# A change to a kernel

A Trainium2 kernel in Tile for eight cores. Each change is traced through the code before it is run; then its result is given, and at the end why.

## The reference

~~~python
import numpy as np
import jax
import jax.numpy as jnp
def _softmax(x, axis=-1):
    return jax.nn.softmax(x, axis=axis)
def _gelu(x):
    return jax.nn.gelu(x, approximate=True)
def _silu(x):
    return jax.nn.silu(x)
def _sigmoid(x):
    return jax.nn.sigmoid(x)
def _layernorm(x, axis=-1, eps=1e-05):
    m = jnp.mean(x, axis=axis, keepdims=True)
    v = jnp.var(x, axis=axis, keepdims=True)
    return (x - m) / jnp.sqrt(v + eps)
def _scatter_add(tgt, idx, src, axis=0):
    return tgt.at[idx].add(src)
def _segment_sum(src, seg, n):
    return jax.ops.segment_sum(src, seg, n)
kernel_name = 'mk_rec_standalone_d1_rec_r8_53cfa7'
def setup_float32(seed: int=0):
    np.random.seed(seed)
    _w = jnp.asarray
    def _rec_inputs():
        import jax
        import jax.numpy as jnp
        _rk = jax.random.key(0)
        r_x = -0.000392918 + 0.999932 * jax.random.normal(jax.random.fold_in(_rk, 1), (2048, 32, 64), jnp.float32)
        return r_x
    r_x = _rec_inputs()
    def _L0_rec_setup():
        import jax, jax.numpy as jnp
        import numpy as np
        BATCH = 1024
        NUM_FIELDS = 32
        EMBED_DIM = 64
        NUM_IX = NUM_FIELDS * (NUM_FIELDS - 1) // 2
        key = jax.random.key(0)
        kx, kk = jax.random.split(key)
        x = jax.random.normal(kx, (BATCH, NUM_FIELDS, EMBED_DIM), dtype=jnp.float32)
        fan = EMBED_DIM + EMBED_DIM
        limit = float(np.sqrt(6.0 / fan))
        kernel = jax.random.uniform(kk, (EMBED_DIM, NUM_IX, EMBED_DIM), dtype=jnp.float32, minval=-limit, maxval=limit)
        return {'x': x, 'kernel': kernel}
    _L0_rec_all = _L0_rec_setup()
    _L0_rec_in = {k: v for k, v in _L0_rec_all.items() if k in ('kernel',)}
    del _L0_rec_all
    return {'r_x': r_x, 'L0_rec_kernel': _L0_rec_in['kernel']}
def reference_float32(r_x, L0_rec_kernel):
    import jax
    import jax.numpy as jnp
    def _L0_rec_ref(x, kernel):
        import jax, jax.numpy as jnp
        import numpy as np
        BATCH = 1024
        NUM_FIELDS = 32
        EMBED_DIM = 64
        NUM_IX = NUM_FIELDS * (NUM_FIELDS - 1) // 2
        num_fields = x.shape[1]
        row, col = np.triu_indices(num_fields, k=1)
        p = x[:, row]
        q = x[:, col]
        out = jnp.einsum('bni,oni,bno->bn', p, kernel, q)
        return out
    y = _L0_rec_ref(r_x, L0_rec_kernel)
    return y
_drawn_inputs = setup_float32
def setup_float32(seed=0):
    import zlib
    import numpy as np
    out = dict(_drawn_inputs(seed))
    spreads = {}
    factors = {}
    for name, (base, spread) in spreads.items():
        noise = np.random.default_rng([zlib.crc32(name.encode()), seed]).standard_normal(out[name].shape)
        drawn = base * np.exp(spread * noise) if base else spread * noise
        out[name] = jnp.asarray(drawn.astype(out[name].dtype))
    for name, factor in factors.items():
        out[name] = (out[name] * factor).astype(out[name].dtype)
    return out
def setup_inputs():
    return {k: jnp.asarray(v).astype(jnp.bfloat16) for k, v in setup_float32(0).items()}
def reference(**inputs):
    out = reference_float32(**{k: v.astype(jnp.float32) for k, v in inputs.items()})
    return jax.tree.map(lambda v: v.astype(jnp.bfloat16), out)
~~~

## The kernel

This version passes the check below.

~~~python
import ml_dtypes
import numpy as np
import concourse.bass as bass
import concourse.tile as tile
from concourse import mybir
from concourse.masks import make_identity
from concourse.replica_groups import get_cc_xor_peer_info
F, E, B = 32, 64, 256
NIX = F * (F - 1) // 2
BF = mybir.dt.bfloat16
FP = mybir.dt.float32
MUL = mybir.AluOpType.mult
ET = mybir.EngineType
CHUNKS = [(13, 12, 14, 15, 11, 10, 9, 8), (3, 2, 1, 0), (5, 4), (7, 6)]
XP = ((0, 8), (8, 12), (12, 14), (14, 16))
HEAD = [[(13, 1), (13, 2)], [(12, 2), (12, 3)], [(12, 1), (14, 1)]]
XD_WAIT = {4: 12000, 8: 8100}
def n0(r):
    return r * (F - 1) - r * (r - 1) // 2
def nof(r, c):
    return n0(r) + c - r - 1
def input_shard_spec():
    return {"r_x": (("core_a", "core_b", "hbm"), None, None)}
class Group:
    def __init__(self, ci):
        self.ci = ci
        self.cells = {}
        self.diag = False
COLS = [sum(61 - 4 * k for k in c) for c in CHUNKS]
def plan_chunk(ci, ks):
    klo, khi = min(ks), max(ks)
    last = ci == len(CHUNKS) - 1
    def group(tiles):
        g = Group(ci)
        for jj, (k, j) in enumerate(tiles):
            for h in range(2):
                g.cells[(h, jj)] = ("p", k, 2 * k + 2 * j + h)
        return g
    head = [[group(t)] for t in HEAD] if ci == 0 else []
    quads, lones, twos, ones = [], [], [], []
    for k in ks[4:] if ci == 0 else ks:
        t = [(k, j) for j in range(1, 16 - k)]
        while len(t) >= 4:
            quads.append([group(t[0:2]), group(t[2:4])])
            t = t[4:]
        if len(t) >= 2:
            twos.append(t[:2])
            t = t[2:]
        ones += t
        if len(twos) == 2:
            lo, hi = sorted(twos)
            twos = []
            quads.append([group([lo[0], hi[0]]), group([lo[1], hi[1]])])
    lones += [group(t) for t in twos]
    ones.sort(key=lambda t: ks.index(t[0]))
    lones += [group(sorted(ones[i:i + 2])) for i in range(0, len(ones), 2)]
    g = Group(ci)
    g.diag = True
    for i, d in enumerate(range(klo // 2, khi // 2 + 1)):
        g.cells[(i // 2, i % 2)] = ("d", d, None)
    lones.insert(0 if last else len(lones), g)
    items = head + quads + [[q] for q in lones]
    groups = [q for it in items for q in it]
    nlo, nhi = n0(2 * klo), n0(2 * khi + 2)
    slots, perm, s = {}, {}, 0
    for g in groups:
        for j in range(2):
            for h in range(2):
                it = g.cells.get((h, j))
                if it is None:
                    continue
                slots[it] = s
                for p in range(2):
                    if it[0] == "p":
                        n = nof(2 * it[1] + p, it[2])
                    else:
                        n = nof(4 * it[1] + 2 * p, 4 * it[1] + 2 * p + 1)
                    perm[(p, (s % 2) * 64 + s // 2)] = n - nlo
                s += 1
    assert s <= 128
    return groups, slots, s, perm, nlo, nhi, items
class Planner:
    PA, PD, AD, AP, DP = 190, 190, 140, 30, 60
    GUARD, WINDOW, GAPS, LONE = 200, 400, (), ()
    def __init__(self, items, free, xa_ready, k_ready, trs, last_direct):
        groups = [g for it in items for g in it]
        for i, g in enumerate(groups):
            g.i = i
        self.items = [[g.i for g in it] for it in items]
        self.cur = []
        self.units, self.unit_of = [], {}
        self.groups, self.xa, self.kr, self.trs, self.xd = groups, dict(xa_ready), k_ready, list(trs), {}
        self.last_direct = last_direct
        self.free = dict(free)
        self.plan = []
        self.tps = [free["pe"], free["pe"]]
        self.tpd = free["pe"]
        self.next = 0
        self.act_q, self.dve_s, self.dve_d, self.red_q = [], [], [], []
        self.dve_hi, self.act_hi, self.pe_hi = [], [], []
        self.left = {}
        for g in groups:
            self.left[g.ci] = self.left.get(g.ci, 0) + 1
        self.mults = dict(self.left)
        self.acc_free = {0: 0.0}
        self.half = None
        self.since = 0
        self.gaps = list(self.GAPS)
        self.gap = self.gaps.pop(0) if self.gaps else 2
        self.end = 0
    def need(self, g):
        t = 0.0
        for it in g.cells.values():
            if it[0] == "p":
                t = max(t, self.xa.get(it[2] // 2, 1e9), self.kr.get(it[1], 0))
            else:
                t = max(t, self.xa.get(2 * it[1], 1e9), self.xa.get(2 * it[1] + 1, 1e9))
        return t
    def partner(self, gi):
        t = 0.0
        for it in self.groups[gi].cells.values():
            t = max(t, self.xa.get(it[1], 1e9) if it[0] == "p" else self.xd.get(it[1], 1e9))
        return t
    def candidates(self):
        c = []
        pe, act, dve = self.free["pe"], self.free["act"], self.free["dve"]
        if self.cur or self.items:
            g = self.groups[self.cur[0] if self.cur else self.items[0][0]]
            t = max(pe, self.need(g))
            if self.tps:
                c.append((max(t, min(self.tps)), 0, "mm_s", None))
            busy = any(n > 0 and self.mults[ci] == 0 for ci, n in self.left.items()) or self.pe_hi
            if self.tpd is not None and not busy and self.next <= self.last_direct and self.since >= self.gap:
                i = self.pick(max(pe, self.tpd))
                if i is not None:
                    t = max(pe, self.tpd, self.need(self.groups[self.items[i][0]]))
                    if not (self.trs and self.trs[0][0] < t + 900) and (not self.tps or min(self.tps) >= t + self.GUARD):
                        c.append((t, 2, "mm_d", i))
        if self.trs and self.tpd is not None:
            c.append((max(pe, self.tpd, self.trs[0][0]), 1, "tr", None))
        if self.pe_hi and (self.tpd is not None):
            c.append((max(pe, self.tpd, self.pe_hi[0][0]), 1, "perm", None))
        for i, (t, g) in enumerate(self.red_q):
            ci = self.groups[g].ci
            if ci in self.acc_free:
                c.append((max(pe, t, self.acc_free[ci]), 3, "red", i))
        if self.act_hi:
            c.append((max(act, self.act_hi[0][0]), 0, "acc", None))
        if self.act_q:
            c.append((max(act, self.act_q[0][0]), 1, "copy", None))
        if self.dve_hi:
            c.append((max(dve, self.dve_hi[0][0]), 0, "hi", None))
        if self.dve_s:
            c.append((max(dve, self.dve_s[0][0], self.partner(self.units[self.dve_s[0][1]][0])), 1, "mul_s", None))
        if self.half is not None:
            c.append((dve, 3, "mul_rest", None))
        if self.dve_d:
            t = max(dve, self.dve_d[0][0], self.partner(self.dve_d[0][1]))
            pair = self.free["pool"] <= t and (self.half is not None or self.ready(t))
            if not pair and self.free["pool"] <= t and self.dve_s and self.dve_s[0][0] < t + self.WINDOW:
                t = max(t, self.dve_s[0][0])
                pair = True
            c.append((t, 0.5 if pair else 2, "mul_d", None))
        return c
    def run(self):
        while True:
            c = [e for e in self.candidates() if e[0] < 1e8]
            if not c:
                assert not self.items and not self.cur and not any(self.left.values())
                return sorted(self.plan, key=lambda e: e[0])
            t, _, op, arg = min(c, key=lambda e: (e[0], e[1], e[3] or 0))
            getattr(self, op)(t, arg)
    def put(self, t, eng, dur, *what):
        self.free[eng] = t + dur
        self.plan.append((t, *what))
        self.end = max(self.end, t + dur)
        return t + dur
    def n(self, g):
        return len(self.groups[g].cells) / 4
    def pick(self, t):
        ci = self.groups[self.cur[0] if self.cur else self.items[0][0]].ci
        same = [i for i, it in enumerate(self.items) if self.groups[it[0]].ci == ci]
        for i in same:
            if len(self.items[i]) == 1 and max(self.need(self.groups[self.items[i][0]]), self.partner(self.items[i][0])) <= t:
                return i
        return same[0] if same else None
    def mm_s(self, t, _):
        if not self.cur:
            self.cur = self.items.pop(0)
            if self.cur[0] in self.LONE and len(self.cur) == 2:
                self.items.insert(0, [self.cur.pop()])
            self.units.append(list(self.cur))
            for i in self.cur:
                self.unit_of[i] = len(self.units) - 1
        g = self.cur.pop(0)
        self.next += 1
        self.tps.remove(min(self.tps))
        self.since += 1
        e = self.put(t, "pe", 270 * self.n(g), "mm1", g, False)
        self.act_q.append((e + self.PA, g))
    def mm_d(self, t, i):
        it = self.items[i]
        g = it.pop(0)
        if not it:
            self.items.pop(i)
        self.next += 1
        self.unit_of[g] = len(self.units)
        self.units.append([g])
        self.tpd = None
        self.since = 0
        self.gap = self.gaps.pop(0) if self.gaps else 2
        e = self.put(t, "pe", 270 * self.n(g), "mm1", g, True)
        self.dve_d.append((e + self.PD, g))
    def tr(self, t, _):
        _, k0, nk = self.trs.pop(0)
        self.tpd = None
        e = self.put(t, "pe", 2 * nk * 70 + 220, "tr", k0, nk)
        self.dve_hi.append((e + self.PD, "xa", k0, nk))
    def perm(self, t, _):
        _, ci = self.pe_hi.pop(0)
        self.tpd = None
        e = self.put(t, "pe", 620, "perm", ci)
        if ci < len(CHUNKS) - 1:
            self.act_hi.append((e + self.PA, ci, "mine"))
        else:
            self.dve_hi.append((e + self.PD, "mine", ci, None))
    def red(self, t, i):
        _, g = self.red_q.pop(i)
        e = self.put(t, "pe", 270 * self.n(g), "red", g)
        ci = self.groups[g].ci
        self.left[ci] -= 1
        if self.left[ci] == 0:
            self.act_hi.append((e + self.PA, ci, "acc"))
    def acc(self, t, _):
        _, ci, kind = self.act_hi.pop(0)
        if kind == "mine":
            e = self.put(t, "act", 172 + COLS[ci] * 2 / 1.4, "mine", ci)
            self.tpd = e + self.AP
            self.put(max(e + 100, self.free["pool"]), "pool", 300, "send", ci)
            return
        e = self.put(t, "act", 530, "acc", ci)
        self.acc_free[ci + 1] = e + self.AP
        self.pe_hi.append((e + self.AP, ci))
    def copy(self, t, _):
        _, g = self.act_q.pop(0)
        e = self.put(t, "act", 172 + 732 * self.n(g), "copy", g)
        self.tps.append(e + self.AP)
        u = self.unit_of[g]
        if self.units[u][-1] == g:
            self.dve_s.append((e + self.AD, u))
    def mul_s(self, t, _):
        u = self.dve_s.pop(0)[1]
        e = self.put(t, "dve", 68 + 534 * sum(self.n(g) for g in self.units[u]), "mult", u, 0)
        self.done(e, u)
    def mul_d(self, t, _):
        if self.free["pool"] <= t:
            self.pool_piece(t)
        g = self.dve_d.pop(0)[1]
        e = self.put(t, "dve", 68 + 1067 * self.n(g), "mult", self.unit_of[g], 0)
        self.done(e, self.unit_of[g])
        self.tpd = e + self.DP
    def pool_piece(self, t):
        if self.half is None:
            r = self.ready(t)
            if not r:
                return
            self.dve_s.remove(r)
            self.half = [r[1], 0]
        u, lo = self.half
        e = self.put(t, "pool", 1160, "pool", u, lo)
        self.half[1] += 1
        if lo + 1 == 2 * len(self.units[u]):
            self.half = None
            self.done(e, u)
    def ready(self, t):
        for r, u in self.dve_s:
            g = self.units[u][0]
            if r <= t and self.partner(g) <= t and self.n(g) == 1 and not self.groups[g].diag:
                return r, u
    def done(self, e, u):
        for g in self.units[u]:
            self.mults[self.groups[g].ci] -= 1
            self.red_q.append((e + self.DP, g))
    def mul_rest(self, t, _):
        (u, lo), self.half = self.half, None
        e = self.put(t, "dve", 68 + 267 * (2 * len(self.units[u]) - lo), "mult", u, lo)
        self.done(max(e, self.free["pool"]), u)
    def hi(self, t, _):
        _, kind, a, b = self.dve_hi.pop(0)
        if kind == "xa":
            e = self.put(t, "dve", 64 + 133 * b, "xa", a, b)
            for k in range(a, a + b):
                self.xa[k] = e + self.DP
            for d in range(a // 8 * 4, a // 8 * 4 + 4) if a in XD_WAIT else ():
                self.xd[d] = e + XD_WAIT[a]
        else:
            e = self.put(t, "dve", 400, "mine", a)
            self.put(max(e + 100, self.free["pool"]), "pool", 300, "send", a)
        self.tpd = e + self.DP
XA0 = {14: 12100, 15: 12100}
KR0 = {13: 11800, 14: 11800, 15: 11800, 12: 12820, 11: 14440, 10: 15500, 9: 16700, 8: 18200, 3: 22300, 2: 25900, 1: 28700, 0: 31750, 5: 37060, 4: 37060, 7: 40540, 6: 40540}
TRS = [(12250, 12, 2), (13620, 8, 4), (19800, 0, 4), (19800, 4, 4)]
FREE = {"pe": 11700, "act": 12000, "dve": 12050, "pool": 13000}
LAST = 8
def best_plan(items):
    p = Planner(items, FREE, XA0, KR0, TRS, sum(len(it) for it in items) - LAST)
    return p.run(), p.units
def kernel(tc, ins, outs):
    nc = tc.nc
    x, kern = ins["r_x"], ins["L0_rec_kernel"]
    out = outs[0]
    plans = [plan_chunk(ci, c) for ci, c in enumerate(CHUNKS)]
    xf = x[:, :, :].rearrange("(t p) f e -> t p (f e)", p=128)
    kap = kern[:, :, :]
    with tc.sbuf_pool(name="const", bufs=1) as cp, tc.sbuf_pool(name="st1", bufs=8) as st1, tc.sbuf_pool(name="st2", bufs=4) as st2, tc.sbuf_pool(name="pr1", bufs=16) as pr1, tc.sbuf_pool(name="pr2", bufs=8) as pr2, tc.sbuf_pool(name="misc", bufs=2) as mp, tc.psum_pool(name="acc", bufs=1) as accp, tc.psum_pool(name="mms", bufs=2) as mms, tc.psum_pool(name="mmd", bufs=1) as mmd:
        xa = cp.tile([128, 16, B], BF, name="xa")
        xd = cp.tile([128, 8, B], BF, name="xd")
        sel = cp.tile([128, 127], BF, name="sel")
        ident = cp.tile([128, 128], BF, name="ident")
        xn = [cp.tile([128, 2, (b - a) * 128], BF, name=f"xn{a}") for a, b in XP]
        make_identity(nc, ident[:])
        nc.vector.memset(sel[:], 0.0)
        nc.vector.memset(sel[:, 63:64], 1.0)
        kts = {}
        def load_x(i, eng):
            a, b = XP[i]
            eng.dma_start(xn[i][:], xf[:, :, a * 128:b * 128].rearrange("t p f -> p t f"))
        def load_k(klo, khi, eng=nc.sync):
            nlo, nhi = n0(2 * klo), n0(2 * khi + 2)
            kt = cp.tile([128, nhi - nlo, E], BF, name=f"kt{klo}")
            for k in range(klo, khi + 1):
                kts[k] = (kt, nlo)
            src = bass.AP(kap.tensor, kap.offset + nlo * E, [[0, 2], [NIX * E, 64], [1, (nhi - nlo) * E]])
            eng.dma_start(kt[:].rearrange("p n e -> p (n e)"), src)
        def kw(r, c, h):
            kt, nlo = kts[r // 2]
            return kt[h * 64:h * 64 + 64, nof(r, c) - nlo, :]
        load_x(3, nc.sync)
        load_k(13, 15)
        load_x(2, nc.sync)
        load_k(12, 12)
        load_x(1, nc.sync)
        for k in (11, 10, 9, 8):
            load_k(k, k)
        load_x(0, nc.sync)
        load_k(3, 3)
        def load_xd(lo):
            a = lo * 8
            nc.sync.dma_start(xd[0:64, a // 2:a // 2 + 4, :], xa[0:64, a:a + 8:2, :])
            nc.sync.dma_start(xd[64:128, a // 2:a // 2 + 4, :], xa[0:64, a + 1:a + 8:2, :])
        perms = [cp.tile([128, 2, p[5] - p[4]], BF, name=f"perm{ci}") for ci, p in enumerate(plans)]
        def load_perm(ci):
            _, _, _, perm, nlo, nhi, _ = plans[ci]
            a = np.zeros((128, 2, nhi - nlo), np.float32)
            for (p, s), n in perm.items():
                a[s, p, n] = 1.0
            t = nc.inline_tensor(a.astype(ml_dtypes.bfloat16).reshape(128, -1), name=f"permt{ci}")
            nc.sync.dma_start(perms[ci][:].rearrange("p a c -> p (a c)"), t[:, :])
        mine = [cp.tile([128, 2, p[5] - p[4]], BF, name=f"mine{ci}") for ci, p in enumerate(plans)]
        every = [cp.tile([128, 8, 2, p[5] - p[4]], BF, name=f"every{ci}") for ci, p in enumerate(plans)]
        def transposes(k0, nk, pool, nm):
            tp = pool.tile([128, nk, B], BF, name=nm)
            i = [j for j, (a, b) in enumerate(XP) if a <= k0 < b][0]
            for k in range(nk):
                o = (k0 - XP[i][0] + k) * 128
                for t in range(2):
                    nc.tensor.transpose(tp[:, k, t * 128:t * 128 + 128], xn[i][:, t, o:o + 128], ident[:])
            return tp
        groups = [g for p in plans for g in p[0]]
        plan, units = best_plan([it for p in plans for it in p[6]])
        where = {g: (u, i) for u, m in enumerate(units) for i, g in enumerate(m)}
        ng = len(groups)
        acc = [accp.tile([128, 2, B], FP, name=f"acc{p}") for p in range(2)]
        started, emitted = set(), {}
        prod, staged, src = {}, {}, {}
        def mm1(gi, direct):
            g = groups[gi]
            pool, nm = (mmd, "tpd") if direct else (mms, "tps")
            tp = pool.tile([128, 2, 2, B], FP, name=nm)
            src[gi] = tp
            for j in range(2):
                for p in range(2):
                    for h in range(2):
                        it = g.cells.get((h, j))
                        if it is None:
                            continue
                        dst = tp[p * 64:p * 64 + 64, h, j, :]
                        if it[0] == "p":
                            _, k, c = it
                            hs = h * 64
                            lhs = kw(2 * k + p, c, h)
                            rhs = xa[hs:hs + 64, c // 2, :]
                        else:
                            kk = 2 * it[1] + p
                            lhs = kw(2 * kk, 2 * kk + 1, 1)
                            rhs = xa[64:128, kk, :]
                        nc.tensor.matmul(dst, lhs, rhs, start=True, stop=True, skip_group_check=True)
        def partner(g):
            if g.diag:
                d = [it[1] for it in g.cells.values()]
                return xd[:, d[0]:d[0] + len(d), :]
            ks = [g.cells[(0, j)][1] for j in range(len(g.cells) // 2)]
            if len(ks) == 1:
                return xa[:, ks[0]:ks[0] + 1, :].to_broadcast([128, 2, B])
            k0, k1 = ks
            ap = xa[:, k0:k0 + 1, :].to_broadcast([128, 2, B]) if k0 == k1 else xa[:, k0:k1 + 1:k1 - k0, :]
            return ap.unsqueeze(1).to_broadcast([128, 2, 2, B])
        def view(g, t, i=0):
            t = t[:, 2 * i:2 * i + 2]
            if g.diag:
                return t.rearrange("p h j b -> p (h j) b")[:, 0:len(g.cells), :]
            if len(g.cells) == 2:
                return t[:, :, 0, :]
            return t
        def buf(d, u, pools, nm):
            if u not in d:
                n = len(units[u])
                d[u] = pools[n - 1].tile([128, 2 * n, 2, B], BF, name=f"{nm}{n}")
            return d[u]
        def stage(gi):
            u, i = where[gi]
            nc.scalar.copy(view(groups[gi], buf(staged, u, (st1, st2), "st"), i), view(groups[gi], src[gi]))
        def mult(u, lo, hi=None, eng=nc.vector):
            g = groups[units[u][0]]
            pr = buf(prod, u, (pr1, pr2), "pr")
            st = staged.get(u, src.get(units[u][0]))
            if g.diag or len(g.cells) < 4:
                return eng.tensor_tensor(view(g, pr), view(g, st), partner(g), op=MUL)
            hi = hi or 2 * len(units[u])
            x = partner(g)[:, 0:1]
            if hi - lo > 1:
                x = x.to_broadcast([128, hi - lo, 2, B])
            return eng.tensor_tensor(pr[:, lo:hi], st[:, lo:hi], x, op=MUL)
        def red(gi):
            g = groups[gi]
            ci = g.ci
            _, slots, ns, _, _, _, _ = plans[ci]
            for j in range(2):
                for h in range(2):
                    it = g.cells.get((h, j))
                    if it is None:
                        continue
                    s = slots[it]
                    q, m = s % 2, s // 2
                    emitted[ci, q] = emitted.get((ci, q), 0) + 1
                    for p in range(2):
                        nc.tensor.matmul(acc[p][q * 64:q * 64 + 64, ci % 2, :], sel[p * 64:p * 64 + 64, 63 - m:127 - m], prod[where[gi][0]][p * 64:p * 64 + 64, 2 * where[gi][1] + h, j, :],
                                         start=(ci, p, q) not in started, stop=emitted[ci, q] == (ns + 1 - q) // 2, skip_group_check=True)
                        started.add((ci, p, q))
        accs = {}
        def acc_out(ci, last):
            a = mp.tile([128, 2, B], BF, name="accs")
            accs[ci] = a
            nc.scalar.copy(a[:, 0, :], acc[0][:, ci % 2, :])
            if last:
                nc.vector.tensor_copy(a[:, 1, :], acc[1][:, ci % 2, :])
            else:
                nc.scalar.copy(a[:, 1, :], acc[1][:, ci % 2, :])
        def perm_mm(ci):
            w = plans[ci][5] - plans[ci][4]
            o = mmd.tile([128, 2, 256], FP, name="tpd")
            for t in range(2):
                for p in range(2):
                    nc.tensor.matmul(o[:, t, 0:w], accs[ci][:, p, t * 128:t * 128 + 128], perms[ci][:, p, :], start=p == 0, stop=p == 1, skip_group_check=True)
            return o[:, :, 0:w]
        def oview(ci, r):
            nlo, nhi = plans[ci][4], plans[ci][5]
            return out[r * B:(r + 1) * B, nlo:nhi].rearrange("(t p) n -> p t n", p=128)
        def send(cc, ci):
            for arm in tc.SwitchCoreId([ET.Pool, ET.SP], n=256):
                rank = arm.logical % 8
                infos = [get_cc_xor_peer_info(arm.logical % 128 ^ rank ^ r, r, node_id_4=arm.node_id_4) for r in range(1, 8)]
                if rank:
                    i = infos[rank - 1]
                    cc.remote_dma(every[ci][:, rank], mine[ci][:], remote_sem=cc.sems[ci], pid=i.peer_pid, routing_id=i.peer_routing_id, dma_engine_mask=i.peer_dma_mask)
                    continue
                nc.sync.dma_start(oview(ci, 0), mine[ci][:])
                cc.wait_inc(cc.sems[ci], sum(bin(i.peer_dma_mask).count("1") for i in infos), acquire=[every[ci][:]])
                nlo, nhi = plans[ci][4], plans[ci][5]
                nc.sync.dma_start(out[B:, nlo:nhi].rearrange("(r p) n -> p r n", p=128), every[ci][:, 1:].rearrange("p r t n -> p (r t) n"))
        with tc.collective(replica_groups=[list(range(8))], shared_outs=[e[:] for e in every], sems=len(CHUNKS)) as cc:
            cc.wait_entry_barrier(synchronizes=[])
            with tc.manual_schedule(engines={ET.PE, ET.Activation, ET.DVE, ET.SP, ET.Pool}):
                warm = mmd.tile([128, 2, 512], FP, name="tpd")
                def dummies(n):
                    for i in range(n):
                        nc.tensor.matmul(warm[0:64, 0, 0:127], sel[:, 0:64], sel[:], start=True, stop=True, skip_group_check=True)
                dummies(17)
                tt = transposes(14, 2, mms, "tps")
                dummies(5)
                nc.vector.tensor_copy(xa[:, 14:16, :], tt[:])
                pend, prev = {}, None
                for _, op, *a in plan:
                    if op == "mm1":
                        mm1(*a)
                    elif op == "copy":
                        stage(a[0])
                    elif op == "mult":
                        prev = mult(*a)
                    elif op == "pool":
                        ins = mult(a[0], a[1], a[1] + 1, nc.gpsimd)
                        if prev is not None:
                            tc.add_manual_dep(ins.ins, prev.ins.name, mybir.DependencyInfo(mybir.DependencyClass.Sync, mybir.DependencyReason.DATA), reason="shared SBUF port")
                    elif op == "send":
                        send(cc, a[0])
                    elif op == "red":
                        red(a[0])
                    elif op == "tr":
                        pend[("x", a[0])] = transposes(a[0], a[1], mmd, "tpd")
                    elif op == "xa":
                        nc.vector.tensor_copy(xa[:, a[0]:a[0] + a[1], :], pend[("x", a[0])][:])
                        if a[0] == 8:
                            load_xd(1)
                            load_perm(0)
                            for k in (2, 1, 0):
                                load_k(k, k)
                        elif a[0] == 4:
                            load_xd(0)
                            load_perm(1)
                            load_k(4, 5)
                            load_k(6, 7)
                            load_perm(2)
                            load_perm(3)
                    elif op == "acc":
                        acc_out(a[0], a[0] == len(CHUNKS) - 1)
                    elif op == "perm":
                        pend[("m", a[0])] = perm_mm(a[0])
                    elif op == "mine":
                        eng = nc.vector.tensor_copy if a[0] == len(CHUNKS) - 1 else nc.scalar.copy
                        eng(mine[a[0]][:], pend[("m", a[0])])
~~~

## The check

Each version is built for the chip and then run in the instruction-level simulator with its race detector on. The run must end, and the outputs must be finite and agree with the reference within bounds. A version can fail by a data race, a semaphore race, a deadlock, NaN or inf, wrong values, a read of memory that it has not written, or a refusal by the build. The simulator fills memory that was never written with NaN and refuses most reads of bytes that still belong to an earlier tile. Tile gives a tile its slot at its first write; tiles of one tag take their slots in the order in which the code first writes them, while other ready work may be reordered; a deadlock over slots is found when the kernel is built.

## Change 1, to the kernel above

~~~diff
--- before.py
+++ after.py
@@ -14,7 +14,6 @@
 CHUNKS = [(13, 12, 14, 15, 11, 10, 9, 8), (3, 2, 1, 0), (5, 4), (7, 6)]
 XP = ((0, 8), (8, 12), (12, 14), (14, 16))
 HEAD = [[(13, 1), (13, 2)], [(12, 2), (12, 3)], [(12, 1), (14, 1)]]
-XD_WAIT = {4: 12000, 8: 8100}
 def n0(r):
     return r * (F - 1) - r * (r - 1) // 2
 def nof(r, c):
@@ -26,7 +25,6 @@
         self.ci = ci
         self.cells = {}
         self.diag = False
-COLS = [sum(61 - 4 * k for k in c) for c in CHUNKS]
 def plan_chunk(ci, ks):
     klo, khi = min(ks), max(ks)
     last = ci == len(CHUNKS) - 1
@@ -79,232 +77,40 @@
                 s += 1
     assert s <= 128
     return groups, slots, s, perm, nlo, nhi, items
-class Planner:
-    PA, PD, AD, AP, DP = 190, 190, 140, 30, 60
-    GUARD, WINDOW, GAPS, LONE = 200, 400, (), ()
-    def __init__(self, items, free, xa_ready, k_ready, trs, last_direct):
-        groups = [g for it in items for g in it]
-        for i, g in enumerate(groups):
-            g.i = i
-        self.items = [[g.i for g in it] for it in items]
-        self.cur = []
-        self.units, self.unit_of = [], {}
-        self.groups, self.xa, self.kr, self.trs, self.xd = groups, dict(xa_ready), k_ready, list(trs), {}
-        self.last_direct = last_direct
-        self.free = dict(free)
-        self.plan = []
-        self.tps = [free["pe"], free["pe"]]
-        self.tpd = free["pe"]
-        self.next = 0
-        self.act_q, self.dve_s, self.dve_d, self.red_q = [], [], [], []
-        self.dve_hi, self.act_hi, self.pe_hi = [], [], []
-        self.left = {}
-        for g in groups:
-            self.left[g.ci] = self.left.get(g.ci, 0) + 1
-        self.mults = dict(self.left)
-        self.acc_free = {0: 0.0}
-        self.half = None
-        self.since = 0
-        self.gaps = list(self.GAPS)
-        self.gap = self.gaps.pop(0) if self.gaps else 2
-        self.end = 0
-    def need(self, g):
-        t = 0.0
-        for it in g.cells.values():
-            if it[0] == "p":
-                t = max(t, self.xa.get(it[2] // 2, 1e9), self.kr.get(it[1], 0))
-            else:
-                t = max(t, self.xa.get(2 * it[1], 1e9), self.xa.get(2 * it[1] + 1, 1e9))
-        return t
-    def partner(self, gi):
-        t = 0.0
-        for it in self.groups[gi].cells.values():
-            t = max(t, self.xa.get(it[1], 1e9) if it[0] == "p" else self.xd.get(it[1], 1e9))
-        return t
-    def candidates(self):
-        c = []
-        pe, act, dve = self.free["pe"], self.free["act"], self.free["dve"]
-        if self.cur or self.items:
-            g = self.groups[self.cur[0] if self.cur else self.items[0][0]]
-            t = max(pe, self.need(g))
-            if self.tps:
-                c.append((max(t, min(self.tps)), 0, "mm_s", None))
-            busy = any(n > 0 and self.mults[ci] == 0 for ci, n in self.left.items()) or self.pe_hi
-            if self.tpd is not None and not busy and self.next <= self.last_direct and self.since >= self.gap:
-                i = self.pick(max(pe, self.tpd))
-                if i is not None:
-                    t = max(pe, self.tpd, self.need(self.groups[self.items[i][0]]))
-                    if not (self.trs and self.trs[0][0] < t + 900) and (not self.tps or min(self.tps) >= t + self.GUARD):
-                        c.append((t, 2, "mm_d", i))
-        if self.trs and self.tpd is not None:
-            c.append((max(pe, self.tpd, self.trs[0][0]), 1, "tr", None))
-        if self.pe_hi and (self.tpd is not None):
-            c.append((max(pe, self.tpd, self.pe_hi[0][0]), 1, "perm", None))
-        for i, (t, g) in enumerate(self.red_q):
-            ci = self.groups[g].ci
-            if ci in self.acc_free:
-                c.append((max(pe, t, self.acc_free[ci]), 3, "red", i))
-        if self.act_hi:
-            c.append((max(act, self.act_hi[0][0]), 0, "acc", None))
-        if self.act_q:
-            c.append((max(act, self.act_q[0][0]), 1, "copy", None))
-        if self.dve_hi:
-            c.append((max(dve, self.dve_hi[0][0]), 0, "hi", None))
-        if self.dve_s:
-            c.append((max(dve, self.dve_s[0][0], self.partner(self.units[self.dve_s[0][1]][0])), 1, "mul_s", None))
-        if self.half is not None:
-            c.append((dve, 3, "mul_rest", None))
-        if self.dve_d:
-            t = max(dve, self.dve_d[0][0], self.partner(self.dve_d[0][1]))
-            pair = self.free["pool"] <= t and (self.half is not None or self.ready(t))
-            if not pair and self.free["pool"] <= t and self.dve_s and self.dve_s[0][0] < t + self.WINDOW:
-                t = max(t, self.dve_s[0][0])
-                pair = True
-            c.append((t, 0.5 if pair else 2, "mul_d", None))
-        return c
-    def run(self):
-        while True:
-            c = [e for e in self.candidates() if e[0] < 1e8]
-            if not c:
-                assert not self.items and not self.cur and not any(self.left.values())
-                return sorted(self.plan, key=lambda e: e[0])
-            t, _, op, arg = min(c, key=lambda e: (e[0], e[1], e[3] or 0))
-            getattr(self, op)(t, arg)
-    def put(self, t, eng, dur, *what):
-        self.free[eng] = t + dur
-        self.plan.append((t, *what))
-        self.end = max(self.end, t + dur)
-        return t + dur
-    def n(self, g):
-        return len(self.groups[g].cells) / 4
-    def pick(self, t):
-        ci = self.groups[self.cur[0] if self.cur else self.items[0][0]].ci
-        same = [i for i, it in enumerate(self.items) if self.groups[it[0]].ci == ci]
-        for i in same:
-            if len(self.items[i]) == 1 and max(self.need(self.groups[self.items[i][0]]), self.partner(self.items[i][0])) <= t:
-                return i
-        return same[0] if same else None
-    def mm_s(self, t, _):
-        if not self.cur:
-            self.cur = self.items.pop(0)
-            if self.cur[0] in self.LONE and len(self.cur) == 2:
-                self.items.insert(0, [self.cur.pop()])
-            self.units.append(list(self.cur))
-            for i in self.cur:
-                self.unit_of[i] = len(self.units) - 1
-        g = self.cur.pop(0)
-        self.next += 1
-        self.tps.remove(min(self.tps))
-        self.since += 1
-        e = self.put(t, "pe", 270 * self.n(g), "mm1", g, False)
-        self.act_q.append((e + self.PA, g))
-    def mm_d(self, t, i):
-        it = self.items[i]
-        g = it.pop(0)
-        if not it:
-            self.items.pop(i)
-        self.next += 1
-        self.unit_of[g] = len(self.units)
-        self.units.append([g])
-        self.tpd = None
-        self.since = 0
-        self.gap = self.gaps.pop(0) if self.gaps else 2
-        e = self.put(t, "pe", 270 * self.n(g), "mm1", g, True)
-        self.dve_d.append((e + self.PD, g))
-    def tr(self, t, _):
-        _, k0, nk = self.trs.pop(0)
-        self.tpd = None
-        e = self.put(t, "pe", 2 * nk * 70 + 220, "tr", k0, nk)
-        self.dve_hi.append((e + self.PD, "xa", k0, nk))
-    def perm(self, t, _):
-        _, ci = self.pe_hi.pop(0)
-        self.tpd = None
-        e = self.put(t, "pe", 620, "perm", ci)
-        if ci < len(CHUNKS) - 1:
-            self.act_hi.append((e + self.PA, ci, "mine"))
+UNITS = """
+0 1 34+37 28 5 4 13 17 20 8 21 49+48 24 26+22 31 32 19 15+18 16 46 41 14 27 6 47 40 2 59+61 53 54 30 44 38 50
+51+52 35+33 36 62 55 45+43 63 56+58 57 11+12 60 64 3 23+25 39 9+10 29 42 7
+"""
+ORDER = """
+m0 t12 k12 c0 m1 x0 c1 t8 m2 k8 c2 m3 x1 M4 m6 p26 c3 c6 r0 m8 x5 x46 M5 c8 m7 r3 p9 c7 x4 x23 m11 M13 r1 m12
+r4 c11 m9 p9 x6 t0 c12 r13 c9 x52 m14 c14 x26 k0 x43 r8 r5 m10 c10 t4 m20 k4 r7 c20 M17 m18 c18 x21 m15 p49 x7
+c15 r11 x49 M21 m26 r12 c26 m25 c25 r14 r10 r2 m22 p8 x10 M24 r6 r9 x17 c22 m23 a0 p8 x12 c23 b0 m29 x13 o0
+x47 M31 m28 r24 c29 p50 m30 r18 r23 c28 r17 x14 m42 c30 M19 c42 m34 r21 x3 m39 r22 c34 r28 p50 x16 M16 c39 m36
+c36 r15 x51 x30 m32 c32 r31 p36 r42 x18 M41 m37 x48 m38 p36 x20 c37 r19 x15 c38 r26 M27 m47 p2 x22 c47 r20 m35
+c35 x32 r32 M40 m43 p2 r36 c43 m51 x25 r30 c51 r27 M54 x2 m33 x29 r29 x24 r39 M53 m46 r38 r34 c33 r16 x28 c46
+m52 M44 x35 r41 m45 r25 c52 m62 p34 c45 c62 r37 r33 r40 x31 r35 x34 x19 M50 a1 m48 m49 r51 r54 c48 p39 x33 r52
+r44 b1 c49 x37 o1 x39 m61 r46 m59 r53 M55 c61 r47 r43 m56 x11 c59 r49 r45 r50 r48 m58 c56 a2 p27 x38 M57 m60
+c58 x27 r55 p41 r61 c60 x42 r59 m64 b2 r62 c64 m63 x41 r57 r58 c63 r56 x44 x45 x40 o2 r60 r64 r63 a3 b3 o3
+"""
+TR = {12: 2, 8: 4, 0: 4, 4: 4}
+def schedule():
+    units = [[int(g) for g in u.split("+")] for u in UNITS.split()]
+    pooled, ops = {}, []
+    for w in ORDER.split():
+        op, a = w[0], int(w[1:])
+        if op in "mM":
+            ops.append(("mm1", a, op == "M"))
+        elif op == "p":
+            ops.append(("pool", a, pooled.get(a, 0)))
+            pooled[a] = pooled.get(a, 0) + 1
+        elif op == "x":
+            ops.append(("mult", a, pooled.get(a, 0)))
+        elif op == "o":
+            ops += [("mine", a), ("send", a)]
         else:
-            self.dve_hi.append((e + self.PD, "mine", ci, None))
-    def red(self, t, i):
-        _, g = self.red_q.pop(i)
-        e = self.put(t, "pe", 270 * self.n(g), "red", g)
-        ci = self.groups[g].ci
-        self.left[ci] -= 1
-        if self.left[ci] == 0:
-            self.act_hi.append((e + self.PA, ci, "acc"))
-    def acc(self, t, _):
-        _, ci, kind = self.act_hi.pop(0)
-        if kind == "mine":
-            e = self.put(t, "act", 172 + COLS[ci] * 2 / 1.4, "mine", ci)
-            self.tpd = e + self.AP
-            self.put(max(e + 100, self.free["pool"]), "pool", 300, "send", ci)
-            return
-        e = self.put(t, "act", 530, "acc", ci)
-        self.acc_free[ci + 1] = e + self.AP
-        self.pe_hi.append((e + self.AP, ci))
-    def copy(self, t, _):
-        _, g = self.act_q.pop(0)
-        e = self.put(t, "act", 172 + 732 * self.n(g), "copy", g)
-        self.tps.append(e + self.AP)
-        u = self.unit_of[g]
-        if self.units[u][-1] == g:
-            self.dve_s.append((e + self.AD, u))
-    def mul_s(self, t, _):
-        u = self.dve_s.pop(0)[1]
-        e = self.put(t, "dve", 68 + 534 * sum(self.n(g) for g in self.units[u]), "mult", u, 0)
-        self.done(e, u)
-    def mul_d(self, t, _):
-        if self.free["pool"] <= t:
-            self.pool_piece(t)
-        g = self.dve_d.pop(0)[1]
-        e = self.put(t, "dve", 68 + 1067 * self.n(g), "mult", self.unit_of[g], 0)
-        self.done(e, self.unit_of[g])
-        self.tpd = e + self.DP
-    def pool_piece(self, t):
-        if self.half is None:
-            r = self.ready(t)
-            if not r:
-                return
-            self.dve_s.remove(r)
-            self.half = [r[1], 0]
-        u, lo = self.half
-        e = self.put(t, "pool", 1160, "pool", u, lo)
-        self.half[1] += 1
-        if lo + 1 == 2 * len(self.units[u]):
-            self.half = None
-            self.done(e, u)
-    def ready(self, t):
-        for r, u in self.dve_s:
-            g = self.units[u][0]
-            if r <= t and self.partner(g) <= t and self.n(g) == 1 and not self.groups[g].diag:
-                return r, u
-    def done(self, e, u):
-        for g in self.units[u]:
-            self.mults[self.groups[g].ci] -= 1
-            self.red_q.append((e + self.DP, g))
-    def mul_rest(self, t, _):
-        (u, lo), self.half = self.half, None
-        e = self.put(t, "dve", 68 + 267 * (2 * len(self.units[u]) - lo), "mult", u, lo)
-        self.done(max(e, self.free["pool"]), u)
-    def hi(self, t, _):
-        _, kind, a, b = self.dve_hi.pop(0)
-        if kind == "xa":
-            e = self.put(t, "dve", 64 + 133 * b, "xa", a, b)
-            for k in range(a, a + b):
-                self.xa[k] = e + self.DP
-            for d in range(a // 8 * 4, a // 8 * 4 + 4) if a in XD_WAIT else ():
-                self.xd[d] = e + XD_WAIT[a]
-        else:
-            e = self.put(t, "dve", 400, "mine", a)
-            self.put(max(e + 100, self.free["pool"]), "pool", 300, "send", a)
-        self.tpd = e + self.DP
-XA0 = {14: 12100, 15: 12100}
-KR0 = {13: 11800, 14: 11800, 15: 11800, 12: 12820, 11: 14440, 10: 15500, 9: 16700, 8: 18200, 3: 22300, 2: 25900, 1: 28700, 0: 31750, 5: 37060, 4: 37060, 7: 40540, 6: 40540}
-TRS = [(12250, 12, 2), (13620, 8, 4), (19800, 0, 4), (19800, 4, 4)]
-FREE = {"pe": 11700, "act": 12000, "dve": 12050, "pool": 13000}
-LAST = 8
-def best_plan(items):
-    p = Planner(items, FREE, XA0, KR0, TRS, sum(len(it) for it in items) - LAST)
-    return p.run(), p.units
+            name = {"c": "copy", "r": "red", "a": "acc", "b": "perm", "t": "tr", "k": "xa"}[op]
+            ops.append((name, a, TR[a]) if op in "tk" else (name, a))
+    return ops, units
 def kernel(tc, ins, outs):
     nc = tc.nc
     x, kern = ins["r_x"], ins["L0_rec_kernel"]
@@ -367,7 +173,7 @@
                     nc.tensor.transpose(tp[:, k, t * 128:t * 128 + 128], xn[i][:, t, o:o + 128], ident[:])
             return tp
         groups = [g for p in plans for g in p[0]]
-        plan, units = best_plan([it for p in plans for it in p[6]])
+        plan, units = schedule()
         where = {g: (u, i) for u, m in enumerate(units) for i, g in enumerate(m)}
         ng = len(groups)
         acc = [accp.tile([128, 2, B], FP, name=f"acc{p}") for p in range(2)]
@@ -490,7 +296,7 @@
                 dummies(5)
                 nc.vector.tensor_copy(xa[:, 14:16, :], tt[:])
                 pend, prev = {}, None
-                for _, op, *a in plan:
+                for op, *a in plan:
                     if op == "mm1":
                         mm1(*a)
                     elif op == "copy":
~~~

### Trace

1. Hunks in order.
 - `XD_WAIT` and `COLS` go.
 - `Planner`, its time tables and `best_plan` go; `UNITS`, `ORDER`, `TR` and `schedule()` come. These fix emission order, unit membership (tags `st1/st2`, `pr1/pr2`), `tps`/`tpd` order and the pool pieces.
 - `plan, units = schedule()`.
 - The loop drops the time field: `for op, *a in plan`.

2. Removed names. `COLS`, `XD_WAIT`, `KR0`, `LAST` and `g.i` were used only inside the deleted blocks. The kernel still needs `p[0]`, `p[4]`, `p[5]` and `CHUNKS`, all present. Tuple shapes: `("mm1", a, op == "M")` fits `mm1(gi, direct)`; `("pool", a, piece)` fits `a[0], a[1]`; `("mult", a, lo)` fits `mult(u, lo)`; `tr`/`xa` carry `TR[a]`. Closed.

3. Do the literal numbers match the groups? By hand from `plan_chunk`:
 - Chunk 0: head 0-2; k=11 3,4; k=10 5,6; k=9 7,8; k=8 9,10; mixed 8/9 11,12; lone [(8,7),(10,5)] 13; diag 14.
 - Chunk 1: k=3 15-20; k=2 21-26; k=1 27-32; k=0 33-38; mixed 0/1 39,40; lone 41; diag 42.
 - Chunk 2: k=5 43-46; k=4 47-50; mixed 51,52; lone 53; diag 54.
 - Chunk 3: k=7 55-58; k=6 59-62; diag 63 (inserted at 0), lone 64.
 
 That is 65 groups. `UNITS` has 39 entries on its first line and 26 on its second, each of 0-64 once.

4. `mult` on a two-group unit uses only the first group's partner. Do both members agree? 34+37 and 35+33 are k=0; 49+48 k=4; 26+22 and 23+25 k=2; 15+18 k=3; 45+43 k=5; 59+61 k=6; 56+58 k=7; 9+10 k=8; 51+52 both (4,5); 11+12 both (8,9). All agree, and none holds a diagonal or a short group. `c48` before `c49` in unit 49+48 is harmless, since `view(..., i)` uses the index from `where`.

5. Is anything read before it is emitted? First trips: `m0` reads xa 14,15, written by the copy before the loop. `x0` needs xa 13, and `k12` precedes it. `m2` needs xa 13 through (12,1): after `k12`. `x46` (group 3) needs xa 11: after `k8`. `M5` reads xa 11,12: after `k8`. `m14` reads xa 8..15. Middle: `m20` reads xa 14,15; `x7` needs xa 3 after `k0`; `m15` reads xa 4,5 after `k4`. `x21` reads xd[4:8], filled by `load_xd(1)` at `k8`; `x51`, `x29`, `x40` read xd[0:4] from `load_xd(0)` at `k4`. `kts` for 2,1,0 comes at `k8`, before `m25`/`M21`; for 4..7 at `k4`, before `m47` and `m62`. Closed.

6. GpSimd cannot touch PSUM, as the Trainium skill's PSUM page says. Pooled units: 26 (group 2), 9 (8), 49 (9+10), 8 (20), 50 (29), 36 (36), 2 (34+37), 34, 39, 27, 41. Every member has a `c` before the first `p`: c2/p26, c8/p9, c9 c10/p49, c34 c37/p2, c51 c52/p34, c45 c43/p39, c59 c61/p27, c56 c58/p41. None is an `M`, and all have 4 cells.

7. Are all slices of `prod` written? Two pieces cover units 9, 8, 50 and 36, which have no `x`; `x26`, `x49`, `x34`, `x39`, `x27`, `x41` start at 1, and `x2` at 2 after two `p2`. Does each red follow? `r8` follows the second `p9`; `r2` follows `x26`; `r34` follows `x2`; `r20` follows both `p8`; `r29` both `p50`; `r36` both `p36`; `r56` follows `x41`. Direct ones: `r44` after `x31`, `r54` after `x29`. No red precedes its product.

8. `tpd`, one slot: warm, t12/k12, t8/k8, M4/x5, M5/x4, M13/x6, t0/k0, t4/k4, M17/x7, M21/x10, M24/x12, b0/o0, M31/x14, M19/x16, M16/x18, M41/x20, M27/x22, M40/x25, M54/x29, M53/x28, M44/x31, M50/x33, b1/o1, M55/x38, M57/x42, b2/o2, b3/o3. Each reader is emitted before the next writer. `tps`, two slots: m3 m6 / c3 c6; m11 m12, c11, m9, c12, c9; m37 m38, c37 c38; m45 m62; m61 m59, c61, m56, c59, m58, c56, m60, c58, c60; m64, c64, m63. Never above two.

9. SBUF slots. `st2` peak: at `c51` live units are 2, 35, 39, 34, exactly 4; `x2` then frees one, and the next new one, `c48`, comes after `x35` and `x34`. `st1` reaches about 4 of 8. `pr1` climbs to 9 around `x22`/`x32`, of 16; `pr2` stays near 4 of 8. `accs` has two slots: a2 follows b0. No slot request waits on a later op.

10. Accumulator banks. `acc[p]` is [128,2,256] fp32, one bank holding both halves; the skill's PSUM page says `first_mm` clears bits over the bank in the written quadrants. So one chunk's reds must end before the next begins. Chunk 0: r0,3,1,4,13,8,5,7,11,12,14,10,2,6,9, fifteen, then `a0`; the next red is `r24`. Chunk 1: `r24`…`r35`, 28 distinct, all of 15-42, then `a1`, then `r51`. Chunk 2: 51,54,52,44,46,53,47,43,49,45,50,48, twelve, then `a2`, then `r55`. Chunk 3: 55,61,59,62,57,58,56,60,64,63, ten, then `a3`. No interleaving, and `stop` counts totals, so order inside a chunk does not matter.

11. Could the engines lock each other? Every dependency found above points backwards in the emitted list, and the manual dependency points from `pool` to the latest earlier `mult`. Per-engine queues following that list therefore have a valid order. SP: all loads are emitted by `k4`, before the first `send`; `perms` precede `b0`. Pool: the pieces after `o0` and `o1` depend on nothing behind a later send.

12. Weighing. No fault turned up. The riskiest new item is the fixed unit and slot order, tightest at `c51`, where `st2` is full; it is closed by `x2`, which frees a slot before the next new one, `c48`; `c34`, `c37` and two `p2` all come earlier than `x2`. The red/acc boundary is closed by `a1` standing before `r51`. The forecast is a pass; the remaining risk is a miscounted token.

Verdict before the run: it passes the check (chance of passing: 94 in 100).

### Result

The version passed the check.

## Why change 1 passed

A near version gave wrong values:

~~~text
AssertionError: relative error 1.000000e+00 > 2e-2
assert 1.0 < 0.02
~~~

From that version to this one:

~~~diff
--- before.py
+++ after.py
@@ -297,5 +297,5 @@
                 nc.vector.tensor_copy(xa[:, 14:16, :], tt[:])
                 pend, prev = {}, None
-                for _, op, *a in plan:
+                for op, *a in plan:
                     if op == "mm1":
                         mm1(*a)
~~~

The easiest place to break was the join between `schedule()` and the loop that emits instructions. `schedule()` returns tuples with no time in front, such as `("mm1", a, op == "M")` and `("send", a)`. `for op, *a in plan` puts the name into `op` and the rest into `a`, so every branch gets its arguments.

The near version differs in that line only. `for _, op, *a in plan` puts the name into `_` and a group, unit, chunk or tile number into `op`. An integer equals none of `"mm1"`, `"copy"`, `"send"`. Two-element tuples still unpack, with `a` empty, so Python raises nothing. After the first copy into `xa` the loop emits nothing: no multiply, no reduction, and no call of `send`, whose body holds the only DMAs into `out`. The message `relative error 1.000000e+00` fits an output still at zero; the zero content is likely, as the message does not print it. The deciding rule is Python's unpacking, read from the code.

Behind that, the fixed `ORDER` also has to hold. Two tight points are `c51`, with four `st2` buffers live and `x2` freeing one, and `r35`, the last red of chunk 1, standing before `r51` in the shared accumulator bank, where the Trainium skill's PSUM page says `first_mm` clears the whole bank's bits on the quadrants written.

The trace in hindsight. Step 2 decided it: it matches the tuples of `schedule()` to the branches, and step 1 records the loop header that fits them; the near version fails on exactly that pairing. Recounting gives 65 groups in 53 units, nine live `pr1` buffers at `x22`, four `st2` at `c51`, and reds of 15, 28, 12 and 10. No count is false. Step 12 names `a1` before `r51` as what closes the accumulator boundary; `a1` reads the other half of the bank, and what the bits ask is that the last red of chunk 1, `r35`, precede `r51`, which step 10 counts correctly. The `st1` figure "about 4 of 8" and `pr2` "near 4" in step 9 are estimates; the pass settles that the slots suffice in this build, and that no token of `ORDER` is wrong in a way the check sees. What the chip does was not run.

To carry over. When a planner that yields timed tuples is replaced by a literal list, check the consumer's unpacking against each new tuple shape: a starred target can shift every field without an error, and an if/elif chain with no final else then emits nothing.
